# A change to a kernel

A Trainium2 kernel in Tile. Each change is traced through the code before it is run; then its result is given, and at the end why.

## The inputs

From the reference program:

~~~python
kernel_name = 'mk_adj_resnorm_d2_adj_512_afa544'
def setup_inputs(seed: int = 0):
    np.random.seed(seed)
    _w = jnp.asarray
    def _rec_inputs():
        import jax
        import jax.numpy as jnp
        _gk = jax.random.key(seed)
        x = -0.0002928 + 1 * jax.random.normal(jax.random.fold_in(_gk, 1), (64, 256, 512), jnp.float32)
        _a = jax.random.bernoulli(jax.random.fold_in(_gk, 2), 0.125, (256, 256))
        _af = _a.astype(jnp.float32)
        adj = _af
        return x, adj
    x, adj = _rec_inputs()
    def _L0_gnn_setup():
        import jax, jax.numpy as jnp
        import numpy as np
        B, N, D, H = (4, 2048, 512, 8)
        HD = D // H
        key = jax.random.key(seed)
        ks = jax.random.split(key, 10)
        x = jax.random.normal(ks[0], (B, N, D), dtype=jnp.float32)
        adj = (jax.random.uniform(ks[1], (N, N)) < 0.1).astype(jnp.float32)
        s = 1.0 / np.sqrt(D)
        Wq = jax.random.normal(ks[2], (D, D), dtype=jnp.float32) * s
        Wk = jax.random.normal(ks[3], (D, D), dtype=jnp.float32) * s
        Wv = jax.random.normal(ks[4], (D, D), dtype=jnp.float32) * s
        Wo = jax.random.normal(ks[5], (D, D), dtype=jnp.float32) * s
        bq = jnp.zeros((D,), jnp.float32)
        bk = jnp.zeros((D,), jnp.float32)
        bv = jnp.zeros((D,), jnp.float32)
        bo = jnp.zeros((D,), jnp.float32)
        return {'x': x, 'adj': adj, 'Wq': Wq, 'bq': bq, 'Wk': Wk, 'bk': bk, 'Wv': Wv, 'bv': bv, 'Wo': Wo, 'bo': bo}
    _L0_gnn_all = _L0_gnn_setup()
    _L0_gnn_in = {k: v for k, v in _L0_gnn_all.items() if k in ('Wq', 'bq', 'Wk', 'bk', 'Wv', 'bv', 'Wo', 'bo', )}
    del _L0_gnn_all
    def _L1_gnn_setup():
        import jax, jax.numpy as jnp
        import numpy as np
        B, N, D, O = (8, 4096, 512, 512)
        key = jax.random.key(seed)
        k1, k2, k3, k4 = jax.random.split(key, 4)
        x = jax.random.normal(k1, (B, N, D), dtype=jnp.float32)
        adj = jax.random.uniform(k2, (N, N), dtype=jnp.float32)
        weight = jax.random.normal(k3, (D, O), dtype=jnp.float32) * 0.02
        bias = jax.random.normal(k4, (O,), dtype=jnp.float32) * 0.02
        return {'x': x, 'adj': adj, 'weight': weight, 'bias': bias}
    _L1_gnn_all = _L1_gnn_setup()
    _L1_gnn_in = {k: v for k, v in _L1_gnn_all.items() if k in ('weight', 'bias', )}
    del _L1_gnn_all
    return {
        "x": x,
        "adj": adj,
        "L0_gnn_Wq": _L0_gnn_in["Wq"],
        "L0_gnn_bq": _L0_gnn_in["bq"],
        "L0_gnn_Wk": _L0_gnn_in["Wk"],
        "L0_gnn_bk": _L0_gnn_in["bk"],
        "L0_gnn_Wv": _L0_gnn_in["Wv"],
        "L0_gnn_bv": _L0_gnn_in["bv"],
        "L0_gnn_Wo": _L0_gnn_in["Wo"],
        "L0_gnn_bo": _L0_gnn_in["bo"],
        "L1_gnn_weight": _L1_gnn_in["weight"],
        "L1_gnn_bias": _L1_gnn_in["bias"],
    }
~~~

## The kernel

This version passes the check below. Parts that the changes do not touch are left out, as marked.

~~~python
import math
from contextlib import ExitStack
import concourse.bass as bass
import concourse.tile as tile
# ... lines 5 to 16 stand in the diff
    good = fast(tc, x, adj, wq, bq, wk, bk, wv, bv, wo, bo, w1, b1, out)
    with tc.If(good < P):
        general(tc, x, adj, wq, bq, wk, bk, wv, bv, wo, bo, w1, b1, out)
def fast(tc, x, adj, wq, bq, wk, bk, wv, bv, wo, bo, w1, b1, out):
    nc = tc.nc
    B, N, D = x.shape
    HD = D // H
    DC = D // P
    NC = N // P
    NP = B // 2
    HF = D // 2
    assert B % 2 == 0 and B > 2 and D == 512 and N == 256 and HD == 64
    qscale = 1.0 / math.sqrt(HD)
    xc = x.rearrange("(t b) (c p) d -> t b c p d", b=2, p=P)
    xb = x.rearrange("(t b) (m i) (d q j) -> t d q i (b m) j", b=2, i=32, d=DC, q=4)
    xr = x.rearrange("(t b) (c p) d -> t p b c d", b=2, p=P)
    outr = out.rearrange("(t b) (c p) d -> t b p c d", b=2, p=P)
    ctx = ExitStack()
# ... lines 35 to 57 stand in the diff
            nc.sync.dma_start(R[p], xr[p])
# ... lines 59 to 71 stand in the diff
                for a in range(2):
# ... lines 73 to 79 stand in the diff
        nc.vector.tensor_tensor(t2, b22, t1, op=OP.subtract)
        nc.vector.tensor_tensor(t3, b22, b12, op=OP.subtract)
        nc.vector.tensor_tensor(t4, b21, t2, op=OP.subtract)
    def by_partition(b, name):
        t = cpool.tile([P, DC], F32, name=name)
        nc.sync.dma_start(t, b.rearrange("(c p) -> p c", p=P))
        return t
    def on_all(b, name):
# ... lines 88 to 124 stand in the diff
        for n, blocks in enumerate(((t[:, 0], t[:, 1]), (b12, t[:, 2]))):
            for d in range(DC):
                nc.tensor.matmul(pm[:, n, :], wide[:, d, :], blocks[d // 2][:, d % 2, :], start=d == 0,
                                 stop=d == DC - 1)
        nc.vector.tensor_tensor(bo_s, bo_s, pm.rearrange("p n e -> p (n e)"), op=OP.add)
    due = []
    def later(n, f, *args):
        due.append([n, f, args])
    def tick():
        for d in due:
            d[0] -= 1
        ready = [d for d in due if d[0] <= 0]
        due[:] = [d for d in due if d[0] > 0]
        for _, f, args in ready:
            f(*args)
    SEVEN = [("a11", 0, 0, True), ("a12", 1, 1, True), ("s2", 4, 0, False), ("s3", 5, 1, True),
             ("s1", 3, 0, False), ("a22", 6, 1, False), ("s4", 2, 0, False)]
    flat = lambda t: t.rearrange("p k b i -> p k (b i)")
    def blocks(lo, hi, b=None):
        cut = flat if b is None else lambda t: t[:, :, b, :]
        return dict(a11=cut(lo[:, 0]), a21=cut(lo[:, 1]), a12=cut(hi[:, 0]), a22=cut(hi[:, 1]))
    def row_sums(rows, sums):
        a11, a21, a12, a22 = (rows[k] for k in ("a11", "a21", "a12", "a22"))
        s1, s2, s4 = (sums[:, i] for i in range(3))
        for i, args in enumerate(((s1, a21, a22, OP.add), (s2, s1, a11, OP.subtract), (a21, a11, a21, OP.subtract),
                                  (s4, a12, s2, OP.subtract))):
            later(i + 1, nc.vector.tensor_tensor, *args)
        rows.update(s1=s1, s2=s2, s3=a21, s4=s4)
        return rows
    def sums_of(name):
        return one.tile([P, 3, 2, HF], F32, name=name)
    BANKS = {}
    def block_product(key, i, rows, w, weight_first):
        name, t, bank, begins = SEVEN[i]
        if begins:
            BANKS[key, bank] = ps_mm.tile([P, 2, HF], F32, name="mm")
        pm = BANKS[key, bank]
        left, right = (w[:, t], rows[name]) if weight_first else (rows[name], w[:, t])
        for j in range(left.shape[-1] // P):
            for k in range(2):
                nc.tensor.matmul(pm[:, j, :], left[:, k, j * P:(j + 1) * P], right[:, k, :],
# ... lines 166 to 187 stand in the diff
        if i in (0, 2, 3, 6):
# ... lines 189 to 232 stand in the diff
        sm = SM[p, u] = one.tile([P, 2, 2, N], F32, name="sm")
        nc.vector.tensor_tensor(sm, E[p, u, 0], E[p, u, 1], op=OP.add)
    def values(p, u):
        g, b = UNITS[u]
        if (p, g) not in O:
            O[p, g] = four.tile([P, NC, 2, 2, P], F32, name="o")
        while (p, u) not in SM:
# ... lines 240 to 275 stand in the diff
        nc.vector.tensor_tensor(R[p][:, b], R[p][:, b], bias[:, None, :].to_broadcast([P, NC, D]), op=OP.add)
    def with_bo(p, b):
        biased(p, b, bo_s)
    def stats(p, layer, b, c):
        if (p, layer) not in ST:
            ST[p, layer] = small.tile([P, 4, nc.vector.BN_AGGR_DIM], F32, name="mv")
        st = small.tile([P, nc.vector.BN_STATS_DIM], F32, name="st")
        nc.vector.bn_stats(st, R[p][:, b, c, :])
        nc.vector.bn_aggr(ST[p, layer][:, 2 * b + c, :], st)
    def rstd_of(p, layer):
# ... lines 286 to 302 stand in the diff
    def onto_r(p, layer, i, rows, w):
# ... lines 304 to 425 stand in the diff
    good = one.tile([P, N // 32], F32, name="good")
    nc.vector.tensor_scalar(good, acc, RANGE, None, op0=OP.is_le)
    least = one.tile([P, 1], F32, name="least")
    nc.vector.tensor_reduce(least, good, AX.X, OP.min)
    count = ps_mm.tile([P, 1], F32, name="mm")
    nc.tensor.matmul(count[0:32], ones, least, start=True, stop=True)
    n_good = one.tile([1, 1], mybir.dt.int32, name="n_good")
    nc.vector.tensor_copy(n_good, count[0:1])
    got = nc.values_load(n_good[0:1, 0:1], min_val=0, max_val=P,
                         skip_runtime_bounds_check_because="it counts partitions")
    ctx.close()
    return got
def general(tc, x, adj, wq, bq, wk, bk, wv, bv, wo, bo, w1, b1, out):
    nc = tc.nc
    B, N, D = x.shape
    DC, NC, G, HG = D // P, N // P, 2, H // 2
    xr = x.rearrange("b (c p) d -> b p c d", p=P)
    outr = out.rearrange("b (c p) d -> b p c d", p=P)
    with ExitStack() as ctx:
        cpool = ctx.enter_context(tc.tile_pool(name="g_consts", bufs=1))
        work = ctx.enter_context(tc.tile_pool(name="g_work", bufs=1))
        small = ctx.enter_context(tc.tile_pool(name="g_small", bufs=2))
        ps_sc = ctx.enter_context(tc.tile_pool(name="g_sc", bufs=1, space=bass.MemoryType.PSUM))
        ps_mm = ctx.enter_context(tc.tile_pool(name="g_mm", bufs=2, space=bass.MemoryType.PSUM))
        ident = cpool.tile([P, P], F32, name="g_ident")
        make_identity(nc, ident)
        def weights(w, name):
            t = cpool.tile([P, DC, D], F32, name=name)
            nc.sync.dma_start(t, w.rearrange("(c p) e -> p c e", p=P))
            return t
        def on_all(b, name):
            t = cpool.tile([P, D], F32, name=name)
            nc.sync.dma_start(t, b.partition_broadcast(P))
            return t
        def by_partition(b, name):
            t = cpool.tile([P, DC], F32, name=name)
            nc.sync.dma_start(t, b.rearrange("(c p) -> p c", p=P))
            return t
        wq_s, wk_s, wv_s = weights(wq, "g_wq"), weights(wk, "g_wk"), weights(wv, "g_wv")
        wo_s, w1_s = weights(wo, "g_wo"), weights(w1, "g_w1")
        bq_s, bk_s = by_partition(bq, "g_bq"), by_partition(bk, "g_bk")
        bv_s, bo_s, b1_s = on_all(bv, "g_bv"), on_all(bo, "g_bo"), on_all(b1, "g_b1")
        adj_s = cpool.tile([P, NC, N], F32, name="g_adj")
        nc.sync.dma_start(adj_s, adj.rearrange("(c p) m -> p c m", p=P))
        mask = cpool.tile([P, NC, N], F32, name="g_mask")
        nc.vector.tensor_scalar(mask, adj_s, -1.0, 1.0, op0=OP.mult, op1=OP.add)
        nc.vector.tensor_scalar(mask, mask, MASKED, None, op0=OP.mult)
        adjT = cpool.tile([P, NC, N], F32, name="g_adjT")
        pt = ps_mm.tile([P, NC, N], F32, name="g_mm")
        for mc in range(NC):
            for c in range(NC):
                nc.tensor.transpose(pt[:, mc, c * P:(c + 1) * P], adj_s[:, c, mc * P:(mc + 1) * P], ident)
        nc.vector.tensor_copy(adjT, pt)
        power = cpool.tile([P, 1], F32, name="g_power")
        nc.gpsimd.memset(power, -0.5)
        def flipped(to, rows, c):
            pt = ps_mm.tile([P, DC, P], F32, name="g_mm")
            for d in range(DC):
                nc.tensor.transpose(pt[:, d, :], rows[:, c, d * P:(d + 1) * P], ident)
            nc.vector.tensor_copy(to[:, :, c * P:(c + 1) * P], pt)
        def product(left, right, n):
            pm = ps_mm.tile([P, n], F32, name="g_mm")
            for d in range(DC):
                nc.tensor.matmul(pm, left(d), right(d), start=d == 0, stop=d == DC - 1)
            return pm
        def layer_norm(y, res, pm):
            nc.vector.tensor_tensor(y, pm, res, op=OP.add)
            st = small.tile([P, nc.vector.BN_STATS_DIM], F32, name="g_st")
            nc.vector.bn_stats(st, y)
            mv = small.tile([P, nc.vector.BN_AGGR_DIM], F32, name="g_mv")
            nc.vector.bn_aggr(mv, st)
            ve = small.tile([P, 1], F32, name="g_ve")
            nc.vector.tensor_scalar(ve, mv[:, 1:2], EPS, None, op0=OP.add)
            rstd = small.tile([P, 1], F32, name="g_rstd")
            nc.gpsimd.tensor_tensor(rstd, ve, power, op=OP.pow)
            nc.vector.tensor_scalar(y, y, mv[:, 0:1], rstd, op0=OP.subtract, op1=OP.mult)
        with tc.For_i(0, B, 1) as i:
            X = work.tile([P, NC, D], F32, name="g_x")
            nc.sync.dma_start(X, xr[bass.ds(i, 1)].rearrange("o p c d -> p (o c) d"))
            XT = work.tile([P, DC, N], F32, name="g_xT")
            for c in range(NC):
                flipped(XT, X, c)
            QT = work.tile([P, DC, N], F32, name="g_qT")
            KT = work.tile([P, DC, N], F32, name="g_kT")
            for w, b, to in ((wq_s, bq_s, QT), (wk_s, bk_s, KT)):
                for c in range(DC):
                    pm = product(lambda d: w[:, d, c * P:(c + 1) * P], lambda d: XT[:, d, :], N)
                    nc.vector.tensor_scalar(to[:, c, :], pm, b[:, c:c + 1], None, op0=OP.add)
            nc.vector.tensor_scalar(QT, QT, 1.0 / math.sqrt(D // H), None, op0=OP.mult)
            V = work.tile([P, NC, D], F32, name="g_v")
            for c in range(NC):
                pm = product(lambda d: XT[:, d, c * P:(c + 1) * P], lambda d: wv_s[:, d, :], D)
                nc.vector.tensor_tensor(V[:, c, :], pm, bv_s, op=OP.add)
                nc.vector.tensor_tensor(X[:, c, :], X[:, c, :], bo_s, op=OP.add)
            O = work.tile([P, NC, D], F32, name="g_o")
            for c in range(NC):
                for g in range(G):
                    sc = ps_sc.tile([P, 2, HG // 2, N], F32, name="g_sc")
                    for a in range(HG // 2):
                        for s in range(2):
                            r = slice(s * 64, (s + 1) * 64)
                            nc.tensor.matmul(sc[:, s, a, :], QT[r, g * 2 + a, c * P:(c + 1) * P],
                                             KT[r, g * 2 + a, :], start=True, stop=True)
                    e = work.tile([P, HG, N], F32, name="g_e")
                    nc.vector.tensor_tensor(e, sc.rearrange("p s a n -> p (s a) n"),
                                            mask[:, c:c + 1, :].to_broadcast([P, HG, N]), op=OP.add)
                    top = small.tile([P, HG], F32, name="g_top")
                    nc.vector.tensor_reduce(top, e, AX.X, OP.max, negate=True)
                    total = small.tile([P, HG], F32, name="g_total")
                    for j in range(HG):
                        nc.scalar.activation(e[:, j, :], e[:, j, :], AF.Exp, bias=top[:, j:j + 1],
                                             accum_out=total[:, j:j + 1])
                    rs = small.tile([P, HG], F32, name="g_rs")
                    nc.vector.reciprocal(rs, total)
                    eT = work.tile([P, NC, HG, P], F32, name="g_eT")
                    for kc in range(NC):
                        pt = ps_mm.tile([P, HG, P], F32, name="g_mm")
                        for j in range(HG):
                            nc.tensor.transpose(pt[:, j, :], e[:, j, kc * P:(kc + 1) * P], ident)
                        nc.vector.tensor_copy(eT[:, kc], pt)
                    pv = ps_mm.tile([P, HG, 64], F32, name="g_mm")
                    for j in range(HG):
                        h = g * HG + 2 * (j % 2) + j // 2
                        for kc in range(NC):
                            nc.tensor.matmul(pv[:, j, :], eT[:, kc, j, :], V[:, kc, h * 64:(h + 1) * 64],
                                             start=kc == 0, stop=kc == NC - 1)
                    for j in range(HG):
                        h = g * HG + 2 * (j % 2) + j // 2
                        nc.vector.tensor_scalar(O[:, c, h * 64:(h + 1) * 64], pv[:, j, :], rs[:, j:j + 1], None,
                                                op0=OP.mult)
            for c in range(NC):
                flipped(XT, O, c)
            for c in range(NC):
                pm = product(lambda d: XT[:, d, c * P:(c + 1) * P], lambda d: wo_s[:, d, :], D)
                layer_norm(X[:, c, :], X[:, c, :], pm)
            for d in range(DC):
                pm = ps_mm.tile([P, N], F32, name="g_mm")
# ... lines 563 to 566 left out
            for c in range(NC):
                nc.vector.tensor_tensor(X[:, c, :], X[:, c, :], b1_s, op=OP.add)
                pm = product(lambda d: QT[:, d, c * P:(c + 1) * P], lambda d: w1_s[:, d, :], D)
# ... lines 570 to 574 left out
def kernel(**inputs):
# ... lines 576 to 581 left out
    arrays, args = {}, []
    for name in _INS:
        a = _np.ascontiguousarray(inputs[name])
        arrays[f"in_{name}_dram"] = a
        args.append(nc.dram_tensor(f"in_{name}_dram", a.shape, _mybir.dt.from_np(a.dtype), kind="ExternalInput").ap())
    for i, (shape, dtype) in enumerate(_OUTS):
        dt = _mybir.dt.from_np(_np.dtype(dtype))
        args.append(nc.dram_tensor(f"out_{i}_dram", shape, dt, kind="ExternalOutput").ap())
# ... lines 590 to 594 left out
~~~

## The check

Each version is built for the chip and then run in the instruction-level simulator with its race detector on. The run must end, and the outputs must be finite and agree with the reference within bounds. A version can fail by a data race, a semaphore race, a deadlock, NaN or inf, wrong values, a read of memory that it has not written, or a refusal by the build. The simulator fills memory that was never written with NaN and refuses most reads of bytes that still belong to an earlier tile. Tile gives a tile its slot at its first write; tiles of one tag take their slots in the order in which the code first writes them, while other ready work may be reordered; a deadlock over slots is found when the kernel is built.

## Change 1, to the kernel above

~~~diff
--- before.py
+++ after.py
@@ -5,12 +5,15 @@
 from concourse import mybir
 from concourse.masks import make_identity
 F32 = mybir.dt.float32
+F32R = mybir.dt.float32r
+I32 = mybir.dt.int32
 AF = mybir.ActivationFunctionType
 OP = mybir.AluOpType
 AX = mybir.AxisListType
 P = 128
 H = 8
 EPS = 1e-5
+FINE = 4096.0
 MASKED = -1000000000.0
 RANGE = 1e15
 def tile_adj_resnorm(tc, x, adj, wq, bq, wk, bk, wv, bv, wo, bo, w1, b1, out):
@@ -35,23 +38,23 @@
     pool = lambda name, bufs, **kw: ctx.enter_context(tc.tile_pool(name=name, bufs=bufs, **kw))
     cpool = pool("consts", 1)
     xpool = pool("xp", 1)
-    two = pool("two", 2)
+    stage = pool("stage", 4)
+    parts = pool("parts", 4)
+    wring = pool("wr", 5)
+    scratch = pool("scratch", 1, space=bass.MemoryType.DRAM)
     rpool = pool("rp", 2)
     one = pool("one", 1)
     qk = pool("qk", 3)
     four = pool("four", 4)
     small = pool("small", 2)
-    ps_at = pool("ps_at", 2, space=bass.MemoryType.PSUM)
+    ps_at = pool("ps_at", 4, space=bass.MemoryType.PSUM)
     ps_mm = pool("ps_mm", 4, space=bass.MemoryType.PSUM)
-    XC, R, XT, Q, K, V, E, SM, O, Y, ST = ({} for _ in range(11))
+    XC, R, XF, XG, XL, XD, Q, K, V, E, SM, O, HL, Y, ST = ({} for _ in range(15))
     def load_x(p, i):
         if p < NP:
-            t = XC[p, i] = xpool.tile([P, D], F32, name=f"x{i}")
-            if p == 0:
-                nc.sync.dma_start(t, xc[p, i % 2, i // 2])
-            else:
-                for q in range(4):
-                    nc.sync.dma_start(t[q * 32:(q + 1) * 32].rearrange("i (m j) -> i m j", j=32), xb[p, i, q])
+            t = XC[p, i] = stage.tile([P, D], F32, name="x")
+            for q in range(4):
+                nc.sync.dma_start(t[q * 32:(q + 1) * 32].rearrange("i (m j) -> i m j", j=32), xb[p, i, q])
     def load_r(p):
         if p < NP:
             R[p] = rpool.tile([P, 2, NC, D], F32, name="r")
@@ -59,13 +62,14 @@
     ones = cpool.tile([P, 32], F32, name="ones")
     nc.gpsimd.memset(ones, 1.0)
     for i in range(4):
-        load_x(0, i)
-    ident = cpool.tile([P, P], F32, name="ident")
+        t = XC[0, i] = four.tile([P, D], F32, name="v")
+        nc.sync.dma_start(t, xc[0, i // 2, i % 2])
+    ident = one.tile([P, P], F32, name="zc")
     make_identity(nc, ident)
     W, B12 = {}, {}
     def weights(name, w, b12, queue, by_head=False):
         t = W[name] = cpool.tile([P, 7, 2, HF], F32, name="w" + name)
-        b12 = B12[name] = one.tile([P, 2, HF], F32, name=b12)
+        b12 = B12[name] = one.tile([P, 2, 2, HF], F32, name=b12)[:, 0]
         for to, k, n in ((t[:, 0], 0, 0), (t[:, 1], 1, 0), (b12, 0, 1), (t[:, 2], 1, 1)):
             quarter = w[k * HF:(k + 1) * HF, n * HF:(n + 1) * HF]
             if by_head:
@@ -73,7 +77,7 @@
                     queue.dma_start(to[:, a], quarter.rearrange("(h a i) e -> a h i e", h=4, a=2)[a])
             else:
                 queue.dma_start(to, quarter.rearrange("(c p) e -> p c e", p=P))
-    def weight_sums(name, _):
+    def weight_sums(name):
         t, b12 = W[name], B12[name]
         b11, b21, b22, t1, t2, t3, t4 = (t[:, i] for i in range(7))
         nc.vector.tensor_tensor(t1, b12, b11, op=OP.subtract)
@@ -88,37 +92,70 @@
         t = cpool.tile([P, D], F32, name=name)
         nc.sync.dma_start(t, b.partition_broadcast(P))
         return t
-    weights("v", wv, "b12", nc.scalar)
+    STREAMED = dict(v=wv, q=wq, k=wk)
+    WP, SCRATCH = {}, {}
+    def load_w(name, p, i):
+        if p < NP:
+            t = wring.tile([P, DC, D], F32R, name="wr")
+            nc.gpsimd.dma_start(t, SCRATCH[name, i])
+            WP[name, p, i] = lambda k: t[:, k]
+    FIRST = {}
+    def first_weight(name, tiles, queue):
+        for k in range(DC):
+            FIRST[name, k] = tiles[k * len(tiles) // DC][:, k % (DC // len(tiles))]
+            SCRATCH[name, k] = scratch.tile([P, DC, D], F32, name=f"{name}{k}") if k < 3 else None
+        n = DC // len(tiles)
+        for i, t in enumerate(tiles):
+            queue.dma_start(t, STREAMED[name][i * n * P:(i + 1) * n * P].rearrange("(c p) e -> p c e", p=P))
+    def split_w(name, k):
+        high, low, diff = (parts.tile([P, D], F32R, name=n) for n in ("high", "low", "diff"))
+        split(FIRST[name, k], one.tile([P, D], F32, name="vc"), high, low, diff)
+        nc.scalar.activation(low, low.bitcast(F32), AF.Copy, scale=FINE)
+        nc.scalar.activation(diff, diff.bitcast(F32), AF.Copy, scale=-1 / FINE)
+        for i, part in enumerate((high, low, diff)):
+            nc.sync.dma_start(SCRATCH[name, i][:, k], part.bitcast(F32))
+    LOADS = [(1 + n // 4, n % 4) for n in range(4 * NP - 4)]
+    def load_next():
+        if LOADS:
+            load_x(*LOADS.pop(0))
+    def split(a, cut, high, low, diff):
+        nc.vector.tensor_scalar(cut.bitcast(I32), a.bitcast(I32), -int(FINE), None, op0=OP.bitwise_and)
+        nc.vector.tensor_tensor(low, a, cut, op=OP.subtract)
+        nc.scalar.activation(high, cut, AF.Copy)
+        nc.vector.scalar_tensor_tensor(diff, low.bitcast(F32), -(FINE + 1), a, op0=OP.mult, op1=OP.add)
+    first_weight("v", [four.tile([P, 2, D], F32, name="o") for _ in range(2)], nc.scalar)
     nc.scalar.activation(small.tile([P, 1], F32, name="table"), ones[:, 0:1], AF.Exp)
-    weights("q", wq, "e0", nc.sync)
+    whole = lambda: [rpool.tile([P, DC, D], F32, name="r")]
+    first_weight("q", whole(), nc.sync)
     bq_s, bk_s = by_partition(bq, "bq"), by_partition(bk, "bk")
-    weights("k", wk, "e1", nc.sync)
+    first_weight("k", whole(), nc.sync)
     adj_s = one.tile([P, NC, N], F32, name="sm")
     nc.sync.dma_start(adj_s, adj.rearrange("(c p) m -> p c m", p=P))
-    load_r(0)
-    load_r(1)
+    for _ in range(4):
+        load_next()
     bv_s = cpool.tile([P, DC], F32, name="bv")
     for d in range(DC):
         nc.sync.dma_start(bv_s[:, d:d + 1], bv.rearrange("(g h a i u) -> g a h i u", h=4, a=2, i=32, u=1)[d // 2, d % 2])
     bo_s, b1_s = on_all(bo, "bo"), on_all(b1, "b1")
     power = cpool.tile([P, 4], F32, name="power")
     nc.gpsimd.memset(power, -0.5)
-    adjT = cpool.tile([P, NC, N], F32, name="adjT")
+    adjT = cpool.tile([P, NC, N], F32R, name="adjT")
+    mask = adjT.bitcast(F32)
     acc = cpool.tile([P, N // 32], F32, name="acc")
-    def adj_t(*_):
+    def adj_t():
         pt = ps_mm.tile([P, NC, N], F32, name="mm")
         for mc in range(NC):
             for c in range(NC):
                 nc.tensor.transpose(pt[:, mc, c * P:(c + 1) * P], adj_s[:, c, mc * P:(mc + 1) * P], ident)
         nc.vector.tensor_copy(adjT, pt)
-        square = one.tile([P, NC, N], F32, name="z")
+        square = one.tile([P, NC, N], F32, name="vc")
         nc.vector.tensor_tensor(square, adj_s, adj_s, op=OP.mult)
         nc.vector.tensor_tensor(square, square, adj_s, op=OP.not_equal)
         nc.vector.memset(acc, 0.0)
         nc.vector.tensor_reduce(acc[:, 0:1], square, AX.XY, OP.max)
         nc.vector.tensor_scalar(acc, acc, RANGE * RANGE, None, op0=OP.mult)
-    def bv_wo(*_):
-        wide = one.tile([P, DC, P], F32, name="z")
+    def bv_wo():
+        wide = one.tile([P, DC, P], F32, name="vc")
         nc.vector.tensor_copy(wide, bv_s[:, :, None].to_broadcast([P, DC, P]))
         pm = ps_mm.tile([P, 2, HF], F32, name="mm")
         t, b12 = W["o"], B12["o"]
@@ -166,22 +203,36 @@
                                  start=begins and j == 0 and k == 0, stop=k == 1, skip_group_check=True)
         return pm
     def x_t(p, i):
-        if i == 0:
-            t = two.tile([P, NC, DC, 2, P], F32, name="xT")
-            XT[p] = dict(t=t, **blocks(t[:, :, 0:2], t[:, :, 2:4]))
-        t = XT[p]["t"]
         xs = XC.pop((p, i))
         if p == 0:
             pt = ps_mm.tile([P, DC, P], F32, name="mm")
+            if i == 0:
+                for d in range(DC):
+                    if d % 2 == 0:
+                        t = qk.tile([P, 2, D], F32, name="kT")
+                    XF[p, d] = t[:, d % 2]
             for d in range(DC):
                 nc.tensor.transpose(pt[:, d, :], xs[:, d * P:(d + 1) * P], ident)
-            nc.scalar.activation(t[:, i // 2, :, i % 2, :], pt, AF.Copy)
+            for d in range(DC):
+                to = XF[p, d][:, i * P:(i + 1) * P]
+                if d % 2:
+                    nc.scalar.activation(to, pt[:, d], AF.Copy)
+                else:
+                    nc.vector.tensor_copy(to, pt[:, d])
         else:
-            nc.vector.transpose(t[:, :, i].rearrange("p c b i -> p b c i"),
-                                xs.rearrange("p (b c i) -> p b c i", b=2, c=NC))
-        load_x(p + 1, i)
-    def x_sums(p, i):
-        row_sums(XT[p], sums_of("xs"))
+            if p > 1:
+                XF[p, i] = xpool.tile([P, D], F32, name="xT")
+                XC[p, i] = xs
+            else:
+                if i % 2 == 0:
+                    XF[p, i], XF[p, i + 1] = (four.tile([P, 2, D], F32, name="o")[:, j] for j in range(2))
+            nc.vector.transpose(XF[p, i], xs)
+            if p == 1:
+                load_next()
+    def x_parts(p, k):
+        XG[p, k], XL[p, k], XD[p, k] = (parts.tile([P, D], F32R, name=n) for n in ("high", "low", "diff"))
+        split(XF.pop((p, k)), XC.pop((p, k)), XG[p, k], XL[p, k], XD[p, k])
+        load_next()
     def assembled(i, pm, out, first):
         half, chunk = ((0, 0), (0, 0), (0, 1), (1, 1), (1, 1), (0, 1), (1, 0))[i]
         to = out(half, chunk)
@@ -189,44 +240,57 @@
             first(to, pm, half)
         else:
             nc.vector.tensor_tensor(to, to, pm, op=OP.add)
-    def q_or_k(p, i, is_k):
-        T, b = (K, bk_s) if is_k else (Q, bq_s)
-        pm = block_product("qk"[is_k], i, XT[p], W["qk"[is_k]], True)
-        def out(g, c):
-            if (p, g) not in T:
-                T[p, g] = qk.tile([P, NC, 2, 2, P], F32, name="kT" if is_k else "qT")
-            return T[p, g][:, c].rearrange("p a b i -> p a (b i)")
-        def first(to, pm, g):
-            for a in range(2):
-                nc.scalar.activation(to[:, a], pm[:, a], AF.Identity, bias=b[:, 2 * g + a:2 * g + a + 1])
-        assembled(i, pm, out, first)
-    def v_rows(p, i):
-        pm = block_product("v", i, XT[p], W["v"], False)
-        def out(g, c):
-            if (p, g) not in V:
-                V[p, g] = four.tile([P, NC, 2, HF], F32, name="v")
-            return V[p, g][:, c]
-        assembled(i, pm, out, lambda to, pm, g: nc.scalar.activation(to, pm, AF.Copy))
-    def q_cols(p, i):
-        q_or_k(p, i, False)
-    def k_cols(p, i):
-        q_or_k(p, i, True)
+    def part_products(name, p, j, rows_first):
+        near = ps_mm.tile([P, D], F32, name="mm")
+        if p < 2:
+            for k in range(DC):
+                left, right = (XF[p, k], FIRST[name, k]) if rows_first else (FIRST[name, k], XF[p, k])
+                nc.tensor.matmul(near, left[:, j * P:(j + 1) * P], right, start=k == 0, stop=k == DC - 1)
+            return near, None
+        far = ps_mm.tile([P, D], F32, name="mm")
+        for i, (xs, to) in enumerate(((XG, near), (XL, near), (XD, far))):
+            for k in range(DC):
+                a, b = xs[p, k], WP[name, p, i](k)
+                left, right = (a, b) if rows_first else (b, a)
+                nc.tensor.matmul(to, left[:, j * P:(j + 1) * P], right, start=k == 0 and i != 1,
+                                 stop=k == DC - 1 and i != 0)
+        return near, far
+    def joined(to, near, far, **kw):
+        nc.scalar.activation(to, near, AF.Identity, scale=1 + 1 / FINE if far else 1.0, **kw)
+        if far:
+            nc.vector.tensor_tensor(to, to, far, op=OP.add)
+    def q_or_k(p, j, is_k):
+        T, b, name = (K, bk_s, "k") if is_k else (Q, bq_s, "q")
+        g, a = divmod(j, 2)
+        if a == 0:
+            T[p, g] = qk.tile([P, 2, 2, N], F32, name=name + "T")
+        joined(T[p, g][:, a].rearrange("p b i -> p (b i)"), *part_products(name, p, j, False), bias=b[:, j:j + 1])
+    def v_rows(p, j):
+        b, c = divmod(j, 2)
+        if c == 0:
+            V[p, b] = four.tile([P, NC, D], F32, name="v")
+        joined(V[p, b][:, c], *part_products("v", p, j, True))
+    def q_cols(p, j):
+        q_or_k(p, j, False)
+    def k_cols(p, j):
+        q_or_k(p, j, True)
     UNITS = [(g, b) for g in range(2) for b in range(2)]
     def scores(p, u):
         g, b = UNITS[u]
         for kc in range(NC):
-            sc = ps_at.tile([P, 2, 2, N], F32, name="at")
+            sc = [ps_at.tile([P, 2, N], F32, name="at") for s in range(2)]
             for a in range(2):
                 for s in range(2):
                     r = slice(s * HD, (s + 1) * HD)
-                    nc.tensor.matmul(sc[:, s, a, :], K[p, g][r, kc, a, b, :], Q[p, g][r, :, a, b, :],
+                    nc.tensor.matmul(sc[s][:, a, :], K[p, g][r, a, b, kc * P:(kc + 1) * P], Q[p, g][r, a, b, :],
                                      start=True, stop=True)
             e = E[p, u, kc] = one.tile([P, 2, 2, N], F32, name=f"e{kc}")
-            nc.scalar.activation(e, sc, AF.Exp, scale=qscale)
+            for s in range(2):
+                nc.scalar.activation(e[:, s], sc[s], AF.Exp, scale=qscale)
             later(1 + kc, masked, p, u, kc)
     def masked(p, u, kc):
         e = E[p, u, kc].rearrange("p s a n -> p (s a) n")
-        nc.vector.tensor_tensor(e, e, adjT[:, kc:kc + 1, :].to_broadcast([P, 4, N]), op=OP.mult)
+        nc.vector.tensor_tensor(e, e, mask[:, kc:kc + 1, :].to_broadcast([P, 4, N]), op=OP.mult)
         if kc:
             later(1, summed, p, u)
     def summed(p, u):
@@ -240,36 +304,39 @@
             tick()
         e = [E.pop((p, u, kc)) for kc in range(NC)]
         sm = SM.pop((p, u))
-        at = ps_at.tile([P, 2, 2, N], F32, name="at")
+        at = ps_at.tile([P, 2, N], F32, name="at")
+        for h in range(4):
+            nc.tensor.matmul(at[h * 32:(h + 1) * 32, 0, :], ones, sm[:, h % 2, h // 2, :], start=True, stop=True)
+        zc = one.tile([P, N], F32, name="zc")
+        nc.scalar.activation(zc, at[:, 0, :], AF.Copy)
+        at = ps_at.tile([P, 2, N], F32, name="at")
         for a in range(2):
             for kc in range(NC):
                 for h in range(4):
-                    col = h * HD + a * 32
-                    nc.tensor.matmul(at[h * 32:(h + 1) * 32, 0, a, :], V[p, g][:, kc, b, col:col + 32],
+                    col = g * HF + h * HD + a * 32
+                    nc.tensor.matmul(at[h * 32:(h + 1) * 32, a, :], V[p, b][:, kc, col:col + 32],
                                      e[kc][:, h % 2, h // 2, :], start=kc == 0, stop=kc == NC - 1)
-        for h in range(4):
-            nc.tensor.matmul(at[h * 32:(h + 1) * 32, 1, 0, :], ones, sm[:, h % 2, h // 2, :], start=True, stop=True)
-        later(1, divided, p, u, at)
-    def divided(p, u, at):
+        vc = one.tile([P, 2, N], F32, name="vc")
+        nc.scalar.activation(vc, at, AF.Copy)
+        later(1, divided, p, u, vc, zc)
+    def divided(p, u, vc, zc):
         g, b = UNITS[u]
         z = one.tile([P, N], F32, name="z")
-        nc.vector.transpose(z, at[:, 1, 0, :])
+        nc.vector.transpose(z, zc)
         z1 = z.rearrange("p (j k) -> p j k", k=32)[:, :, 0]
         rz = small.tile([P, N // 32], F32, name="rz")
         nc.vector.reciprocal(rz, z1)
-        rs = one.tile([P, N], F32, name="rs")
+        rs = one.tile([P, N], F32, name="zc")
         nc.vector.transpose(rs, rz[:, :, None].to_broadcast([P, N // 32, 32]))
         nc.vector.tensor_tensor(O[p, g][:, :, :, b, :].rearrange("p c a i -> p a c i"),
-                                at[:, 0].rearrange("p a (c i) -> p a c i", c=NC),
+                                vc.rearrange("p a (c i) -> p a c i", c=NC),
                                 rs.rearrange("p (c i) -> p c i", c=NC)[:, None].to_broadcast([P, 2, NC, P]), op=OP.mult)
         seen = small.tile([P, N // 32], F32, name="seen")
         nc.gpsimd.tensor_tensor(seen, rz, z1, op=OP.add)
         nc.gpsimd.tensor_tensor(acc, acc, seen, op=OP.add)
-        if p == NP - 1:
-            if u == 0:
-                PART[0] = sums_of("xs")
+        if p >= NP - 2:
             if g == 1:
-                PART[0, b] = row_sums(blocks(O[p, 0], O[p, 1], b), PART[0][:, :, :, b * P:(b + 1) * P])
+                by_batch(p, 0, b, O[p, 0], O[p, 1])
         elif u == 3:
             O[p] = row_sums(blocks(O.pop((p, 0)), O.pop((p, 1))), sums_of("ys"))
     def biased(p, b, bias):
@@ -286,17 +353,22 @@
         mv = ST[p, layer]
         ve = small.tile([P, 4], F32, name="ve")
         nc.vector.tensor_scalar(ve, mv[:, :, 1], EPS, None, op0=OP.add)
-        rstd = ST[p, layer, "r"] = small.tile([P, 4], F32, name="rstd")
+        ST[p, layer, "r"] = rstd, less = [small.tile([P, 4], F32, name=n) for n in ("rstd", "less")]
         nc.gpsimd.tensor_tensor(rstd, ve, power, op=OP.pow)
+        nc.vector.scalar_tensor_tensor(less, mv[:, :, 0], -1.0, rstd, op0=OP.mult, op1=OP.mult)
     def normed(p, layer):
-        mv, rstd = ST.pop((p, layer)), ST.pop((p, layer, "r"))
+        rstd, less = ST.pop((p, layer, "r"))
+        ST.pop((p, layer))
         for b in range(2):
             for c in range(NC):
                 i = 2 * b + c
-                nc.vector.tensor_scalar(R[p][:, b, c, :], R[p][:, b, c, :], mv[:, i, 0:1], rstd[:, i:i + 1],
-                                        op0=OP.subtract, op1=OP.mult)
+                nc.scalar.activation(R[p][:, b, c, :], R[p][:, b, c, :], AF.Identity, scale=rstd[:, i:i + 1],
+                                     bias=less[:, i:i + 1])
             if layer:
                 nc.sync.dma_start(outr[p, b], R[p][:, b])
+            elif b == 0:
+                for half in range(2):
+                    halves(p, b, half)
         if layer:
             R.pop(p)
             load_r(p + 2)
@@ -304,122 +376,166 @@
         pm = block_product("r", i, rows, w, False)
         out = lambda half, c: R[p][:, :, c, half * HF:(half + 1) * HF]
         assembled(i, pm, out, lambda to, pm, half: nc.vector.tensor_tensor(to, to, pm, op=OP.add))
-        at = later if p == NP - 2 and layer else lambda n, f, *args: f(*args)
         if i >= 5:
             for b in range(2):
-                at(10, stats, p, layer, b, 6 - i)
+                stats(p, layer, b, 6 - i)
         if i == 6:
-            at(10, rstd_of, p, layer)
-            later(11 if p == NP - 2 and layer else 1, normed, p, layer)
+            rstd_of(p, layer)
+            later(1, normed, p, layer)
     def o_proj(p, i):
         while p not in O:
             tick()
         onto_r(p, 0, i, O[p], W["o"])
+    def halves(p, b, half):
+        if half == 0:
+            hl = one.tile([P, 2, NC, HF], F32R, name="hl")
+        elif p < NP - 2:
+            hl = one.tile([P, 3, NC, HF], F32R, name="ys")
+        else:
+            hl = qk.tile([P, 2, NC, HF], F32R, name=("qT", "kT")[b])
+        HL[p, b, half] = hl
+        r = R[p][:, b, :, half * HF:(half + 1) * HF]
+        nc.scalar.activation(hl[:, 0], r, AF.Copy)
+        nc.vector.tensor_tensor(hl[:, 1], r, hl[:, 0].bitcast(F32), op=OP.subtract)
     def adj_x(p, i):
         b, half = divmod(i, 2)
         if b == 0:
-            Y[p, half] = four.tile([P, NC, 2, 2, P], F32, name="o")
+            Y[p, half] = four.tile([P, NC, 2, 2, P], F32, name="v" if p == NP - 2 else "o")
+        while (p, b, half) not in HL:
+            tick()
+        hl = HL.pop((p, b, half))
         pm = ps_mm.tile([P, 2, N], F32, name="mm")
         for j in range(2):
-            d = half * 2 + j
             for mc in range(NC):
-                nc.tensor.matmul(pm[:, j, :], R[p][:, b, mc, d * P:(d + 1) * P], adjT[:, mc, :],
-                                 start=mc == 0, stop=mc == NC - 1)
+                for i in range(2):
+                    nc.tensor.matmul(pm[:, j, :], hl[:, i, mc, j * P:(j + 1) * P], adjT[:, mc, :],
+                                     start=mc == 0 and i == 0, stop=mc == NC - 1 and i == 1)
         nc.scalar.activation(Y[p, half][:, :, :, b, :].rearrange("p c j i -> p j c i"), pm.rearrange("p j (c i) -> p j c i", c=NC), AF.Copy)
         if half:
             later(1, biased, p, b, b1_s)
-        if p == NP - 1:
-            if i == 1:
-                PART[1] = sums_of("ys")
+        if p < NP - 2 and b == 0:
+            later(1, halves, p, 1, half)
+        if p >= NP - 2:
             if half:
-                PART[1, b] = row_sums(blocks(Y[p, 0], Y[p, 1], b), PART[1][:, :, :, b * P:(b + 1) * P])
-        elif i == 3:
+                by_batch(p, 1, b, Y[p, 0], Y[p, 1])
+        elif b and half:
             Y[p] = row_sums(blocks(Y.pop((p, 0)), Y.pop((p, 1))), sums_of("ys"))
     def last(p, i):
         onto_r(p, 1, i, Y[p], W["1"])
     PART = {}
-    def part(layer, b, i):
-        p = NP - 1
-        while (layer, b) not in PART:
+    def by_batch(p, layer, b, lo, hi):
+        if b == 0:
+            if (p, layer) == (NP - 1, 0):
+                PART[p, layer] = sums_of("ys")
+            else:
+                t = wring.tile([P, DC, D], F32, name="wr")
+                PART[p, layer] = t[:, 0:3].rearrange("p s (k e) -> p s k e", k=2)
+        PART[p, layer, b] = row_sums(blocks(lo, hi, b), PART[p, layer][:, :, :, b * P:(b + 1) * P])
+    def part(p, layer, b, i):
+        while (p, layer, b) not in PART:
             tick()
-        pm = block_product(("r", b), i, PART[layer, b], W["o1"[layer]], False)
+        pm = block_product(("r", b), i, PART[p, layer, b], W["o1"[layer]], False)
         out = lambda half, c: R[p][:, b:b + 1, c, half * HF:(half + 1) * HF]
         add = lambda to, pm, half: nc.vector.tensor_tensor(to, to, pm, op=OP.add)
         assembled(i, pm[:, 0:1], out, add)
         if i >= 5:
             c = 6 - i
-            r = R[p][:, b, c]
             st = small.tile([P, nc.vector.BN_STATS_DIM], F32, name="st")
-            nc.vector.bn_stats(st, r)
+            nc.vector.bn_stats(st, R[p][:, b, c])
             mv = small.tile([P, nc.vector.BN_AGGR_DIM], F32, name="mv1")
             nc.vector.bn_aggr(mv, st)
             ve = small.tile([P, 1], F32, name="ve1")
             nc.vector.tensor_scalar(ve, mv[:, 1:2], EPS, None, op0=OP.add)
             rstd = small.tile([P, 1], F32, name="rstd1")
             nc.gpsimd.tensor_tensor(rstd, ve, power[:, 0:1], op=OP.pow)
-            later(1, finished, layer, b, c, mv, rstd)
-    def finished(layer, b, c, mv, rstd):
-        r = R[NP - 1][:, b, c]
-        nc.vector.tensor_scalar(r, r, mv[:, 0:1], rstd, op0=OP.subtract, op1=OP.mult)
+            less = small.tile([P, 1], F32, name="less1")
+            nc.vector.scalar_tensor_tensor(less, mv[:, 0:1], -1.0, rstd, op0=OP.mult, op1=OP.mult)
+            later(1, finished, p, layer, b, c, rstd, less)
+    def finished(p, layer, b, c, rstd, less):
+        r = R[p][:, b, c]
+        nc.scalar.activation(r, r, AF.Identity, scale=rstd, bias=less)
         if layer:
-            nc.sync.dma_start(outr[NP - 1, b, :, c], r)
+            nc.sync.dma_start(outr[p, b, :, c], r)
+        elif c == 0:
+            for half in range(2):
+                halves(p, b, half)
     def last_window():
-        w = NP - 1
-        s, a = ([lambda u=u, f=f: f(w, u) for u in (0, 2, 1, 3)] for f in (scores, values))
-        o, y, l = ([lambda i=i, f=f: f(w - 1, i) for i in range(n)] for f, n in ((o_proj, 7), (adj_x, 4), (last, 7)))
-        bo_b = [lambda b=b: with_bo(w, b) for b in range(2)]
-        po, pl = ([[lambda b=b, i=i, layer=layer: part(layer, b, i) for i in range(7)] for b in range(2)] for layer in range(2))
-        py = [[lambda b=b, i=i: adj_x(w, 2 * b + i) for i in range(2)] for b in range(2)]
+        p, q = NP - 2, NP - 1
+        chain = lambda p, layer, b: [(part, p, layer, b, i) for i in range(7)]
+        y = lambda p, b: [(adj_x, p, 2 * b), (adj_x, p, 2 * b + 1)]
         mixed = lambda m, n: [f for pair in zip(m, n) for f in pair]
-        for f in (s[0:1] + o[0:4] + bo_b + a[0:1] + s[1:2] + o[4:7] + a[1:2] + s[2:3] + y[0:2] + a[2:3] + s[3:4] + y[2:] +
-                  l[0:2] + a[3:4] + mixed(l[2:], po[0][:5]) + mixed(po[1][:2], po[0][5:]) + po[1][2:] + py[0] +
-                  pl[0][:2] + mixed(py[1], pl[0][2:4]) + mixed(pl[1][:3], pl[0][4:]) + pl[1][3:]):
-            f()
+        seq = [(values, p, 3), (scores, q, 0)] + y(p, 0)
+        m, n = chain(p, 1, 0), chain(p, 0, 1)
+        seq += mixed(m[:2], n[:2]) + [(with_bo, q, 0), (values, q, 0), (scores, q, 2)] + mixed(m[2:], n[2:])
+        seq += [(with_bo, q, 1), (values, q, 2), (scores, q, 1)] + y(p, 1)
+        m, n = chain(p, 1, 1), chain(q, 0, 0)
+        seq += mixed(m[:2], n[:2]) + m[2:3] + [(values, q, 1), (scores, q, 3)]
+        seq += n[2:3] + m[3:4] + n[3:5] + m[4:5] + n[5:] + m[5:] + [(values, q, 3)] + y(q, 0)
+        m, n = chain(q, 1, 0), chain(q, 0, 1)
+        seq += n[:2] + m[:1] + n[2:4] + m[1:2] + n[4:] + m[2:5]
+        seq += mixed(y(q, 1), m[5:]) + chain(q, 1, 1)
+        for f, *args in seq:
+            f(*args)
             tick()
         while due:
             tick()
     def between(w):
         pre = [w + 1] if w + 1 < NP else []
         post = [w - 1] if w >= 1 else []
-        a = lambda f, n, t: [(t, f, p, i) for p in pre for i in range(n)]
-        z = lambda f, n, t: [(t, f, p, i) for p in post for i in range(n)]
-        both = lambda m, n: [s for pair in zip(m, n) for s in pair] if m and n else m + n
-        o, v, q, k = z(o_proj, 7, 1.72), a(v_rows, 7, 1.72), a(q_cols, 7, 1.72), a(k_cols, 7, 1.72)
-        bo_steps = [(0.0, with_bo, w, b) for b in range(2) if 0 <= w < NP]
-        x_steps = [(0.0, x_t, w + 2, i) for i in range(4) if w + 2 < NP]
-        wk = both(z(last, 7, 1.72), k)
+        a = lambda f, n: [(f, p, i) for p in pre for i in range(n)]
+        z = lambda f, n: [(f, p, i) for p in post for i in range(n)]
+        o, l, y = z(o_proj, 7), z(last, 7), z(adj_x, 4)
+        v, q, k = a(v_rows, 4), a(q_cols, 4), a(k_cols, 4)
+        bo_steps = [(with_bo, w, b) for b in range(2) if 0 <= w < NP]
+        x_steps = [(x_t, w + 2, i) for i in range(4) if w + 2 < NP]
+        x_parts_ = [(x_parts, w + 2, i) for i in range(4) if w + 2 < NP]
+        x_all = [s for pair in zip(x_steps, x_parts_) for s in pair]
+        load = lambda *what: [(load_w, n, w + 1 + d, i) for n, d, i in what]
+        slot = [None]
         if w == -1:
-            return [(0.45, x_t, 0, 0), (0.45, x_t, 0, 1), (0.0, weight_sums, "v", 0)] + v[:2] + \
-                [(0.45, x_t, 0, 2), (0.45, x_t, 0, 3), (0.0, x_sums, 0, 0)] + q[:2] + v[2:4] + \
-                [(0.0, weight_sums, "q", 0)] + v[4:] + q[2:4] + [(0.0, weight_sums, "k", 0)] + q[4:] + \
-                [(0.45, adj_t, 0, 0)] + k[:2] + x_steps[:2] + k[2:4] + x_steps[2:] + k[4:]
+            seq = [(x_t, 0, i) for i in range(4)]
+            split_v, split_q = ([(split_w, n, i) for i in range(4)] for n in "vq")
+            for i in range(4):
+                seq += v[i:i + 1] + split_v[i:i + 1]
+            for i in range(4):
+                seq += q[i:i + 1] + split_q[i:i + 1]
+            seq += [(adj_t,)]
+            for i in range(4):
+                seq += k[i:i + 1] + x_steps[i:i + 1]
+            return seq + load(("v", 2, 0), ("v", 2, 1), ("v", 2, 2), ("q", 2, 0), ("q", 2, 1))
         if w == 0:
-            weights("1", w1, "b12", nc.sync)
-            v[4:4] = [(0.0, weight_sums, "1", 0)]
-            q[:0] = [(0.0, lambda *_: weights("o", wo, "b12", nc.sync, True), 0, 0)]
-            q[4:4] = [(0.86, bv_wo, 0, 0), (0.0, weight_sums, "o", 0)]
-        return a(x_sums, 1, 0.0) + both(o, v) + q[:3] + z(adj_x, 4, 1.72) + q[3:5] + bo_steps + q[5:] + \
-            wk[:2] + x_steps[:2] + wk[2:4] + x_steps[2:] + wk[4:]
+            weights("1", w1, "hl", nc.sync)
+            split_k = [(split_w, "k", i) for i in range(4)]
+            return slot + v + [(weight_sums, "1"), (weights, "o", wo, "hl", nc.sync, True)] + slot + q[:3] + split_k + \
+                slot + q[3:] + k[:1] + [(bv_wo,), (weight_sums, "o"), (load_r, 0)] + k[1:2] + slot + k[2:] + bo_steps + \
+                x_all + [(load_r, 1)]
+        v += load(("q", 0, 2), ("k", 0, 0), ("k", 0, 1))
+        q += load(("k", 0, 2), ("v", 1, 0), ("v", 1, 1))
+        after_k = load(("v", 1, 2), ("q", 1, 0), ("q", 1, 1)) + x_all if w + 2 < NP else []
+        seq = slot + v[:2] + o[:1] + v[2:3] + o[1:2] + v[3:] + o[2:3] + slot + o[3:4] + q[:1] + o[4:5] + q[1:2] + \
+            o[5:] + q[2:] + slot + y[:2] + k[:1] + y[2:] + k[1:2] + bo_steps[:1] + l[:1] + k[2:3] + bo_steps[1:] + \
+            l[1:2] + k[3:] + after_k
+        if w < NP - 2:
+            return seq + slot + l[2:]
+        o0 = [(part, w, 0, 0, i) for i in range(7)]
+        return seq + l[2:3] + slot + l[3:4] + o0[:1] + l[4:5] + o0[1:3] + l[5:6] + o0[3:5] + l[6:] + o0[5:]
     def window(w):
-        steps = between(w)
-        slots = [(f, w, u) for u in range(4) for f in (scores, values)] if 0 <= w < NP else []
-        whole, done, n = sum(s[0] for s in steps), 0.0, len(slots)
-        while steps or slots:
-            if slots and done >= whole * (n - len(slots)) / n - 1e-6:
-                f, p, u = slots.pop(0)
-                f(p, u)
-            elif steps:
-                t, f, p, i = steps.pop(0)
-                f(p, i)
-                done += t
-                tick()
+        units = [(w - 1, 3)] + [(w, u) for u in range(4)]
+        for step in between(w):
+            if step is None:
+                before = units.pop(0)
+                if before[0] >= 0:
+                    values(*before)
+                scores(*units[0])
             else:
-                f, p, u = slots.pop(0)
-                f(p, u)
-                tick()
+                f, *args = step
+                f(*args)
+            tick()
     with tc.manual_schedule(engines={mybir.EngineType.PE, mybir.EngineType.DVE}):
         window(-1)
-    for w in range(NP - 1):
+    with tc.manual_schedule(engines={mybir.EngineType.PE}):
+        window(0)
+    for w in range(1, NP - 1):
         window(w)
     with tc.manual_schedule(engines={mybir.EngineType.PE}):
         last_window()
~~~

### Trace

1. Hunks in order.
 - Constants: F32R, I32, `FINE = 4096.0`.
 - Pools: `stage`, `parts`, `wring`, DRAM `scratch`; `ps_at` has 4 buffers. Pair 0 of x borrows tag `v`, `ident` borrows `zc`, b12 uses tag `hl`.
 - wq/wk/wv first live in `o`/`r` tiles (`FIRST`), are split into three parts and sent through DRAM to ring `wr`. adjT becomes F32R.
 - `x_t`/`x_parts`: XF, XG, XL, XD. `part_products` replaces the seven-product scheme for q, k, v.
 - `scores`/`values`: one-bank tiles, PSUM copied to `zc`/`vc`.
 - Norm runs on ScalarE with `less`; `halves` feeds `adj_x`; the last two pairs go by batch; the schedule is rewritten.

2. Space, in bytes per partition.
 - consts: 128 + 96 + 4096 + 32 + 2048 + 32 + 28672 = 35104.
 - xT 2048; stage 8192; parts 3·4·2048 = 24576; wr 5·8192 = 40960; r 16384.
 - one: zc 1024, vc 2048, sm 4096, hl 4096, e0 and e1 8192, z 1024, ys 6144, three small 96 = 26720.
 - qk 24576; four 32768; small 12·2·32 = 768.
 - Total 212096. The Trainium skill (SBUF) gives about 208 KiB usable, so about 700 bytes remain. `general` opens its pools after `ctx.close()`. PSUM is 4 + 4 one-bank tiles = 8 banks. It fits, narrowly.

3. Is the split arithmetic right? With G = cut and L = a − G, diff = −4097·L + a = G − 4096·L. Weights store G, 4096·L and −diff/4096 = L − G/4096. near = GaGb + 4096·LaLb. far = GaLb + LaGb − GaGb/4096 − 4096·LaLb. `joined` forms near·(1 + 1/4096) + far = GaGb + LaLb + GaLb + LaGb, the full product. Rounding diff to about 12 bits costs near 2^-24. The start flags: near starts at i=0, k=0, continues through i=1 and stops there; far has its own bank. The sums are right.

4. Is the layout consistent? For p=0, XC[0,i] is batch i//2, chunk i%2, and PE transposes put tokens at i·128, so XF[0,d] is features × (b, token). For p≥1 the load puts (q, i) on partitions and (b m) j on the free axis; the 32×32 transpose gives feature q·32+j and token 32m+i, the same order. FIRST[name,k] holds rows 128k onward for both the two-tile and one-tile forms. Q chunk j holds heads 2j and 2j+1, so T[p,g][:,a] with halves s is head 4g+2a+s. `values` reads V column g·256+h·64+a·32 with e[:, h%2, h//2], the same head. O partitions are (h, i), matching the by_head wo. Closed.

5. Does a float32r operand arrive illegally? `load_w` casts F32 DRAM to F32R on gpsimd; the Trainium skill (DMA) says such a destination casts and must go through SWDGE. The scratch writes use `part.bitcast(F32)` on sync, with no cast. Other F32R tiles are engine outputs. Pairs 0 and 1 use F32 on both sides. Closed.

6. Tag `kT`, 3 slots: XF[0] takes two, K[0,0] the third. K[0,1], first written at k_cols(0,2), needs an XF[0] tile, yet k_cols(0,3) still reads those. Is this a cycle? The waiting instruction is the ScalarE activation of j=2. The j=3 matmuls need XF, FIRST and a PSUM bank; mm tiles k0..k3 need four, and adj_t's is released by its copy. The x_t(1,2) step between them is DVE work on `o` tiles. Matmuls of j=3 therefore run first, XF is released, and the activation follows. No cycle. K[1,0] takes the other XF tile, and K[1,1] follows scores(0,1).

7. Tag `o`: FIRST v takes two, XF[1] two. O[0,0] comes at the second slot of window 0, after v(1,3), the last read of FIRST v; O[0,1] at the fourth. O[1,0] is written in window 1, after k(1,3) freed XF[1]. In a middle window w, Y[w-1] follows all seven o_proj(w-1) steps, and O[w+1] finds Y[w-1]'s slots free after last(w-1). Tag `r`: FIRST q ends at q(1,3), before `(load_r, 0)`; FIRST k ends at k(1,3), before load_r(1). split_k comes earlier. Tag `v`: V[w+1] takes V[w-1], whose last reader values(w-1,3) is the first slot. Closed.

8. Ring `wr`: v0 v1 v2 q0 q1 for pair 2, then q2 k0 k1 after v, then k2 and the next v0 v1 after q, then v2 q0 q1 after k. Each load replaces consumed tiles. At window NP-2, p = NP suppresses loads, so slots are free when by_batch(NP-2, 0, 0) takes one. The k scratch is written in window 0 and first read in window 1. Closed.

9. `ys`: O's sums are read by o_proj 0..6, then half 1 of `halves`, then Y's sums after adj_x(3), then O[w] in the next window after `last`. `hl`: b12 of "1", then of "o", then halves; each earlier reader (weight_sums, bv_wo, adj_x) precedes. The inner `for i in range(2)` in `adj_x` shadows i, but later conditions use b and half. Does the b1 bias corrupt `halves(p,1,·)`? biased(p,0) touches R[:,0] only, and biased(p,1) follows adj_x(3). Closed.

10. Are the delayed row sums emitted before their readers? O: divided at the first slot's tick, then s1, s2, s3, s4 at v0, v1, o0, v2; s2 is read first at o2. Y: s1 at y3's tick, s2 at k1, s3 at the bias step, s4 at l0; l2 comes later. Final chain(q,1,1): s1 at y, s2 at m6, s3 at item 0, s4 at item 1, and s2 is read at item 2. All precede.

11. Last window: keys ("r", b) are interleaved only for opposite b, so BANKS never mixes chains. Two chains hold at most four mm banks, and adj_x comes where at most one chain is open. halves(NP-2, 0, 1) finds the third qT slot and halves(·, 1, 1) the third kT slot. finished c=1 precedes c=0, which starts halves.

12. PSUM: sc[s] gives each row tile its own bank; the Trainium skill (PSUM) says that different row tiles may not access the same bank at the same time. In `at`, the start of a=1 clears only bits of a finished a=0 region. zc and rs share one slot: transpose(z, zc) reads zc before rs is written. Norm: scale rstd, bias −mean·rstd is the same affine map. ident's `zc` slot is released after adj_t, before the first zc.

13. Forecast: no fault was met. The riskiest access is K[0,1] waiting on XF[0], closed by j=3's matmuls needing only a free mm bank; next is the margin of about 700 bytes. The version should pass.

Verdict before the run: it passes the check (chance of passing: 80 in 100).

### Result

The version deadlocked.

~~~text
DeadlockException: Deadlock detected!
Tile o_408 (needed by I-410, InstStreamTranspose from kernel.py::229) is waiting for a slot of tag 'o' (without tag= or offset=, a tile's tag is its name) of pool 'four' (bufs=4); all of that tag's slots are held by o_108, o_109, o_381, o_382.
Tile wr_1009 (needed by I-1010, InstDMACopy from kernel.py::100) is waiting for a slot of tag 'wr' (without tag= or offset=, a tile's tag is its name) of pool 'wr' (bufs=5); all of that tag's slots are held by wr_428, wr_430, wr_432, wr_434, wr_436.
Tile x_411 (needed by I-412, InstDMACopy from kernel.py::57) is waiting for a slot of tag 'x' (without tag= or offset=, a tile's tag is its name) of pool 'stage' (bufs=4); all of that tag's slots are held by x_143, x_148, x_384, x_396.
Tile xT_823 (needed by I-824, InstStreamTranspose from kernel.py::229) is waiting for a slot of tag 'xT' (without tag= or offset=, a tile's tag is its name) of pool 'xp' (bufs=1); all of that tag's slots are held by xT_809.
Tile r_727 (needed by I-728, InstDMACopy from kernel.py::61) is waiting for a slot of tag 'r' (without tag= or offset=, a tile's tag is its name) of pool 'rp' (bufs=2); all of that tag's slots are held by r_117, r_126.
If the tiles on a line above must be live at the same time, raise bufs= for their tag or give some of them another tag.
  line 706, in kernel: with _tile.TileContext(nc) as tc:
~~~

## Trying a fix

The first line names `o_408`, wanted by the transpose in `x_t`, while tag `o` is held by `o_108`, `o_109`, the two `FIRST` tiles of wv, and by `o_381`, `o_382`. Step 7 counts two `o` tiles for `XF[1]`, but the generator added by the change calls `four.tile` once for each `j`: four half-used tiles, so six with wv against `bufs=4`. The wv tiles stay live until `v_rows(1, 3)` in window 0, which needs all of `XF[1]`; the third transpose therefore never gets a slot. The `x`, `wr`, `xT` and `r` lines wait on work behind it. One tile must serve each two chunks, as the tile for pair 0 does with `d % 2`. More buffers would not fit: one more `four` slot per tag costs 8192 bytes against about 700.

~~~diff
--- before.py
+++ after.py
@@ -226,5 +226,6 @@
             else:
                 if i % 2 == 0:
-                    XF[p, i], XF[p, i + 1] = (four.tile([P, 2, D], F32, name="o")[:, j] for j in range(2))
+                    t = four.tile([P, 2, D], F32, name="o")
+                    XF[p, i], XF[p, i + 1] = t[:, 0], t[:, 1]
             nc.vector.transpose(XF[p, i], xs)
             if p == 1:
~~~

`XF[1]` now takes two `o` tiles, so wv and pair 1 fill exactly four slots. `O[0, 0]` follows the last read of wv, and `O[1, 0]` follows `k_cols(1, 3)`. Each half still receives one whole transpose, and no space is added. The remaining risk is a later fault that the deadlock hid: the order of the slots in later windows, or the accuracy of the float32r parts. Recounting `kT`, `wr`, `hl` and `ys` shows no second cycle. Chance of passing: 80 in 100.

The patched version passed the check.

The run confirms that one shared tile per two chunks removes the deadlock, that the hidden work then builds, and that the outputs agree within the bounds; nothing was run on a chip. The patch cures the fault: it removes the surplus demand, adds no ordering and gives up no part of the change. The printed code shows no second place to mend: the list in `scores` really needs two tiles, one for each `s`.

## Why change 1 failed

Tile gives a tile its slot at its first write, and an expression inside a generator runs once for each item. So every pass over `four.tile(...)` demands another slot once its tile is written, even if only a slice is kept. The wv tiles cannot give way, since each `v_rows` product sums over every `k`.

Before the change this demand did not exist: `x_t` made one `xT` tile of pool `two` at `i == 0` and wrote all four chunks of a pair into it, and wv lay outside pool `four`: three of its quarters in a tile of `consts`, the fourth in tile `b12` of pool `one`.

On a chip. The build stops while the instructions are being ordered, so no program exists and nothing reaches a chip.

The trace in hindsight. Step 7 is where the forecast went wrong: "FIRST v takes two, XF[1] two." That is the count for one call per even `i`, but the printed expression was not expanded.

The pair 0 branch just above shows the contrast: `t = qk.tile([P, 2, D], F32, name="kT")` is called once per even `d`, and the slice `t[:, d % 2]` is taken twice.

Step 6 also passed over the place. It called x_t(1,2) DVE work on `o` tiles without asking whether a slot was free. Its finding on `kT` agrees with the run of the patched version. The byte total in step 2 recounts to 212096, but a space total does not bear on slot demand within a tag. Step 13's claim that no fault was met falls with step 7.

To carry over. When a change puts new tiles under a tag, count the `tile()` calls that its comprehensions and generators really make. Those tiles that must be live at once, together with the tiles still held under that tag, may not exceed its `bufs`.
